# Start of the column-term matmuls in the tile-by-tile blocks of the first product on the tensor engine

A Trainium2 kernel in raw Bass, reviewed for correctness before it was run.

## The reference

~~~python
import numpy as np
import jax
import jax.numpy as jnp
def _softmax(x, axis=-1):
    return jax.nn.softmax(x, axis=axis)
def _gelu(x):
    return jax.nn.gelu(x, approximate=True)
def _silu(x):
    return jax.nn.silu(x)
def _sigmoid(x):
    return jax.nn.sigmoid(x)
def _layernorm(x, axis=-1, eps=1e-05):
    m = jnp.mean(x, axis=axis, keepdims=True)
    v = jnp.var(x, axis=axis, keepdims=True)
    return (x - m) / jnp.sqrt(v + eps)
def _scatter_add(tgt, idx, src, axis=0):
    return tgt.at[idx].add(src)
def _segment_sum(src, seg, n):
    return jax.ops.segment_sum(src, seg, n)
kernel_name = 'mk_xattn_ffn_d1_seqx_r2_a8d380'
def setup_inputs(seed: int=0):
    np.random.seed(seed)
    _w = jnp.asarray
    def _rec_inputs():
        import jax
        import jax.numpy as jnp
        _rk = jax.random.key(seed)
        x = -0.000125 + 0.9999 * jax.random.normal(jax.random.fold_in(_rk, 1), (2, 1024, 2048), jnp.float32)
        _lenS = 1024 - jax.random.randint(jax.random.fold_in(_rk, 7), (2,), 0, max(1, 1024 // 4) + 1, jnp.int32)
        _lenS2 = 2048 - jax.random.randint(jax.random.fold_in(_rk, 8), (2,), 0, max(1, 2048 // 4) + 1, jnp.int32)
        _ctx_4096P = jax.random.normal(jax.random.fold_in(_rk, 11), (2, 16, 2048), jnp.float32)
        _ctx_4096c = jax.random.dirichlet(jax.random.fold_in(_rk, 511), 0.3 * jnp.ones((16,), jnp.float32), (2, 2048))
        _ctx_4096t = jnp.einsum('bsk,bkd->bsd', _ctx_4096c, _ctx_4096P)
        _ctx_4096t = _ctx_4096t * jax.lax.rsqrt(jnp.mean(jnp.square(_ctx_4096t)) + 1e-12) * 0.953939
        ctx_4096 = -5.72187e-05 + 0.999849 * (_ctx_4096t + 0.3 * jax.random.normal(jax.random.fold_in(_rk, 611), (2, 2048, 2048), jnp.float32))
        return (x, ctx_4096)
    x, ctx_4096 = _rec_inputs()
    def _L0_xattn_setup():
        import jax, jax.numpy as jnp
        import numpy as np
        QMIN = 0.0
        QMAX = 255.0
        def fake_quant(x, scale, zp):
            s = scale.reshape(())
            z = zp.reshape(())
            q = jnp.clip(jnp.round(x / s + z), QMIN, QMAX)
            return (q - z) * s
        key = jax.random.key(seed)
        k1, k2 = jax.random.split(key)
        B, M, K, N = (4, 1024, 2048, 2048)
        x1 = jax.random.normal(k1, (B, M, K), dtype=jnp.float32)
        x2 = jax.random.normal(k2, (B, K, N), dtype=jnp.float32)
        x1_scale = jnp.full((1,), 8.0 / 255.0, dtype=jnp.float32)
        x1_zp = jnp.full((1,), 128.0, dtype=jnp.float32)
        x2_scale = jnp.full((1,), 8.0 / 255.0, dtype=jnp.float32)
        x2_zp = jnp.full((1,), 128.0, dtype=jnp.float32)
        return {'x1': x1, 'x2': x2, 'x1_scale': x1_scale, 'x1_zp': x1_zp, 'x2_scale': x2_scale, 'x2_zp': x2_zp}
    _L0_xattn_all = _L0_xattn_setup()
    _L0_xattn_in = {k: v for k, v in _L0_xattn_all.items() if k in ('x1_scale', 'x1_zp', 'x2_scale', 'x2_zp')}
    del _L0_xattn_all
    def _L0_ffn_setup():
        import jax, jax.numpy as jnp
        import numpy as np
        B, T, D_IN, D_OUT = (8, 1024, 2048, 2048)
        N_LORAS, RANK = (16, 32)
        SCALING = 1.0
        key = jax.random.key(seed)
        ks = jax.random.split(key, 8)
        std = 1.0 / D_IN ** 0.5
        x = jax.random.normal(ks[0], (B, T, D_IN), dtype=jnp.float32)
        idx = jax.random.randint(ks[1], (B,), 0, N_LORAS)
        gate = jax.nn.one_hot(idx, N_LORAS, dtype=jnp.float32)
        kernel = jax.random.normal(ks[2], (D_IN, D_OUT), dtype=jnp.float32) * std
        bias = jnp.zeros((D_OUT,), dtype=jnp.float32)
        lora_A = jax.random.normal(ks[3], (N_LORAS, RANK, D_IN), dtype=jnp.float32) * std
        lora_B = jax.random.normal(ks[4], (N_LORAS, D_OUT, RANK), dtype=jnp.float32) * 0.01
        lora_A_shared = jax.random.normal(ks[5], (RANK, D_IN), dtype=jnp.float32) * std
        lora_B_shared = jax.random.normal(ks[6], (D_OUT, RANK), dtype=jnp.float32) * 0.01
        return {'x': x, 'gate': gate, 'kernel': kernel, 'bias': bias, 'lora_A': lora_A, 'lora_B': lora_B, 'lora_A_shared': lora_A_shared, 'lora_B_shared': lora_B_shared}
    _L0_ffn_all = _L0_ffn_setup()
    _L0_ffn_in = {k: v for k, v in _L0_ffn_all.items() if k in ('gate', 'kernel', 'bias', 'lora_A', 'lora_B', 'lora_A_shared', 'lora_B_shared')}
    del _L0_ffn_all
    return {'x': x, 'ctx_4096': ctx_4096, 'L0_xattn_x1_scale': _L0_xattn_in['x1_scale'], 'L0_xattn_x1_zp': _L0_xattn_in['x1_zp'], 'L0_xattn_x2_scale': _L0_xattn_in['x2_scale'], 'L0_xattn_x2_zp': _L0_xattn_in['x2_zp'], 'L0_ffn_gate': _L0_ffn_in['gate'], 'L0_ffn_kernel': _L0_ffn_in['kernel'], 'L0_ffn_bias': _L0_ffn_in['bias'], 'L0_ffn_lora_A': _L0_ffn_in['lora_A'], 'L0_ffn_lora_B': _L0_ffn_in['lora_B'], 'L0_ffn_lora_A_shared': _L0_ffn_in['lora_A_shared'], 'L0_ffn_lora_B_shared': _L0_ffn_in['lora_B_shared']}
def reference(x, ctx_4096, L0_xattn_x1_scale, L0_xattn_x1_zp, L0_xattn_x2_scale, L0_xattn_x2_zp, L0_ffn_gate, L0_ffn_kernel, L0_ffn_bias, L0_ffn_lora_A, L0_ffn_lora_B, L0_ffn_lora_A_shared, L0_ffn_lora_B_shared):
    import jax
    import jax.numpy as jnp
    def _L0_xattn_ref(x1, x2, x1_scale, x1_zp, x2_scale, x2_zp):
        import jax, jax.numpy as jnp
        import numpy as np
        QMIN = 0.0
        QMAX = 255.0
        def fake_quant(x, scale, zp):
            s = scale.reshape(())
            z = zp.reshape(())
            q = jnp.clip(jnp.round(x / s + z), QMIN, QMAX)
            return (q - z) * s
        q1 = fake_quant(x1, x1_scale, x1_zp)
        q2 = fake_quant(x2, x2_scale, x2_zp)
        return jnp.matmul(q1, q2)
    def _L0_ffn_ref(x, gate, kernel, bias, lora_A, lora_B, lora_A_shared, lora_B_shared):
        import jax, jax.numpy as jnp
        import numpy as np
        B, T, D_IN, D_OUT = (8, 1024, 2048, 2048)
        N_LORAS, RANK = (16, 32)
        SCALING = 1.0
        base_out = jnp.matmul(x, kernel) + bias
        b = gate.shape[0]
        x_flat = x.reshape(b, -1, x.shape[-1])
        A_eff = jnp.einsum('bn,nri->bri', gate, lora_A)
        B_eff = jnp.einsum('bn,nor->bor', gate, lora_B)
        Ax = jnp.einsum('bri,bti->btr', A_eff, x_flat)
        delta_flat = jnp.einsum('bor,btr->bto', B_eff, Ax)
        Ax_s = jnp.einsum('ri,bti->btr', lora_A_shared, x_flat)
        delta_flat = delta_flat + jnp.einsum('or,btr->bto', lora_B_shared, Ax_s)
        delta = delta_flat.reshape(x.shape[:-1] + (kernel.shape[-1],))
        return base_out + (SCALING * delta).astype(base_out.dtype)
    x = x + _L0_xattn_ref(_layernorm(x, axis=-1), ctx_4096, L0_xattn_x1_scale, L0_xattn_x1_zp, L0_xattn_x2_scale, L0_xattn_x2_zp)
    x = x + _L0_ffn_ref(_layernorm(x, axis=-1), L0_ffn_gate, L0_ffn_kernel, L0_ffn_bias, L0_ffn_lora_A, L0_ffn_lora_B, L0_ffn_lora_A_shared, L0_ffn_lora_B_shared)
    return x
_drawn_inputs = setup_inputs
def setup_inputs(seed=0):
    import zlib
    import numpy as np
    out = dict(_drawn_inputs(seed))
    spreads = {'L0_ffn_bias': (0.0, 2.0)}
    factors = {'L0_ffn_gate': 8.0,
     'L0_ffn_lora_A': 8.0,
     'L0_ffn_lora_B': 8.0,
     'L0_ffn_lora_A_shared': 29.247,
     'L0_ffn_lora_B_shared': 29.643,
     'L0_ffn_kernel': 8.0}
    for name, (base, spread) in spreads.items():
        noise = np.random.default_rng([zlib.crc32(name.encode()), seed]).standard_normal(out[name].shape)
        drawn = base * np.exp(spread * noise) if base else spread * noise
        out[name] = jnp.asarray(drawn.astype(out[name].dtype))
    for name, factor in factors.items():
        out[name] = (out[name] * factor).astype(out[name].dtype)
    return out
~~~

## The kernel before

This version passed the check below.

Parts that the change does not touch are left out, as marked.

~~~python
from contextlib import ExitStack
import concourse.bass as bass
from concourse import mybir
F32 = mybir.dt.float32
F16 = mybir.dt.float16
BF16 = mybir.dt.bfloat16
I32 = mybir.dt.int32
I16 = mybir.dt.int16
ALU = mybir.AluOpType
ACT = mybir.ActivationFunctionType
AX = mybir.AxisListType
RED = bass.bass_isa.ReduceOp
P = 128
ROUND = 1.5 * 2.0 ** 23
CENTRE = 127.0
ONES = 2.0 ** 5
COL_SCALE = 2.0 ** -16
EPS = 1e-5
Y_SCALE = 2.0 ** 9
A_TOP = 2.0 ** 3
P_SCALE = 2.0 ** -9
W_TOP = 2.0 ** 13
TINY = 2.0 ** -40
EXPONENT = 0x7F800000
def build(nc, x, ctx_in, par, w, bias, lora_a, lora_b, lora_as, lora_bs, out):
    NBATCH, TOK, D = x.shape
    KT = D // P
    TILES = TOK // P
    NW = 512
    NBLK = D // NW
    NG = 4
    GU = KT // NG
    NGATE = par.shape[1] - 4
    RANK = lora_bs.shape[0]
    NQ = lora_a.shape[2]
    GPB = NGATE // NBATCH
    GT = TOK // GPB
    TPG = GT // P
    RQ = RANK // NQ
    GQ = RQ * NGATE
    R2 = 2 * RANK
    ag_scratch = nc.dram_tensor("ag_scratch", (P, NGATE, KT, RANK), F32, kind="Internal").ap()
    a_scratch = nc.dram_tensor("a_scratch", (NGATE, P, KT, 2 * R2), F16, kind="Internal").ap()
    q_scratch = nc.dram_tensor("q_scratch", (TILES, P, D), BF16, kind="Internal").ap()
    bg_scratch = nc.dram_tensor("bg_scratch", (RANK, NGATE, D), F32, kind="Internal").ap()
# ... lines 46 to 51 left out
    with ExitStack() as es:
        def sb(name, shape, dt):
            return es.enter_context(nc.sbuf_tensor(name, shape, dt))
        def sem(name):
            return es.enter_context(nc.semaphore(name))
# ... lines 57 to 69 left out
        psum = es.enter_context(nc.psum_tensor("psum", [P, 8, NW], F32))
# ... lines 71 to 83 left out
        KC = KT // NBLK
# ... lines 85 to 113 left out
        RC = sc[:, 30:38]
        RSUM0 = 38
        RSUM = sc[:, RSUM0:RSUM0 + TILES]
        MV = sc[:, 46:48]
        WMX = sc[:, 48:48 + NG]
        CW0, CB0, INVS0 = 52, 56, 70
        def of_block(first, j):
            return sc[:, first + j:first + j + 1] if isinstance(j, int) else sc[:, bass.ds(j + first, 1)]
        BMX = sc[:, 60:60 + NBLK + 1]
        MV2 = sc[:, 80:84].rearrange("p (i m) -> p i m", i=2)
        VEPS2, ROOT2, RSTD2, T2 = [sc[:, 84 + 2 * i:86 + 2 * i] for i in range(4)]
        SCALE1, SHIFT1 = 92, 96
        AMX = sc[:, 112:112 + 4]
        NEG_HALF = sc[:, 104:106]
        def pair_cols(first, p):
            return sc[:, first + 2 * (p % 2):first + 2 * (p % 2) + 2]
        def tile_col(first, t):
            return sc[:, first + t % 4:first + t % 4 + 1]
        stage_in = [sem("stage_in0"), sem("stage_in1")]
        act_conv = sem("act_conv")
# ... lines 134 to 200 left out
        X_USES = NBLK * NG
        PER_B = X_USES + NBLK * (NG + 2)
        MAXED = 2
# ... lines 204 to 238 left out
        CB = TILES - 1
        ax_bank = [TILES - 1, TILES - 2, 0, 1]
        LNB = 3
        LNL = LNB * (NBLK - 2)
        saved_by = [LNB - LNB // 2, LNB // 2]
        SAVED = [(NBLK - 2) * n + (TILES - LNL) // 2 for n in saved_by]
# ... lines 245 to 248 left out
        BLOCK_IN = MAXED // 2 + NG // 2 + 4
        block = es.enter_context(nc.Block())
        @block.sync
        def _(sp):
# ... lines 253 to 264 left out
            def load_ctx(b, j, gs):
                for g in gs:
                    i = grp1(b, j, g)
                    if j or g >= 2:
                        sp.wait_ge(act_conv, act1(b, j, g) - 1)
                    elif b:
# ... lines 271 to 525 left out
        def _(act):
# ... lines 527 to 564 left out
            def conv_ctx(b, j, g, n_in):
                i = grp1(b, j, g)
                act.wait_ge(stage_in[i % 2], n_in)
                if b or j >= 2:
                    act.wait_ge(*ctx_freed(b, j, g))
                act.activation(ring_i[:, g, j % 2, :, :], stage[:, i % 2, :, :], ACT.Relu, bias=Z2, scale=IS2).then_inc(act_conv, 1)
# ... lines 571 to 665 left out
            ctx_block(0, 0, [0])
            relu_rows(2)
            relu_rows(3)
            ctx_block(0, 0, [1])
            sum_rows(0)
            ctx_block(0, 0, [2])
            relu_rows(4)
            sum_rows(1)
            relu_rows(5)
            ctx_block(0, 0, [3])
            sum_rows(2)
            sum_rows(3)
            relu_rows(6)
            relu_rows(7)
            sum_rows(4)
            sum_rows(5)
            for b in range(NBATCH):
                def column(j):
                    n = b * NBLK + j
                    act.wait_ge(csum_full, n + 1)
                    if b and j < 2:
                        act.wait_ge(biased, b * NBLK * TILES)
                    act.activation(col_parts[:, n % 2, :], psum[:, CB, :], ACT.Copy, scale=D1).then_inc(col_hi, 1)
                def row_terms(first, last):
                    for t in range(TILES):
                        v = x2[:, t, first * NW:last * NW]
                        act.activation(v, v, ACT.Identity, bias=RC[:, t:t + 1]).then_inc(with_row, 1)
                if b == 0:
                    act.wait_ge(gmat_in, 1)
                    column(0)
                    sum_rows(6)
                    sum_rows(7)
                    act.wait_ge(rows_ready, b + 1)
                    row_terms(0, 1)
                    ctx_block(b, 1, [0, 1])
                    for k in range(2 * KC):
                        a_eff_out(k)
                    ctx_block(b, 1, [2])
                    for k in range(2 * KC, 3 * KC):
                        a_eff_out(k)
                    ctx_block(b, 1, [3])
                    for k in range(3 * KC, KT):
                        a_eff_out(k)
                    for n in range(8):
                        b_eff_out(n)
                    row_terms(1, NBLK)
                else:
                    act.wait_ge(rows_ready, b + 1)
                    ctx_block(b, 1, [0])
                    column(0)
                    ctx_block(b, 1, [1])
                    act.wait_ge(res_in[0], 16)
                    row_terms(0, 1)
                    ctx_block(b, 1, [2, 3])
                for j in range(1, NBLK):
                    if j < NBLK - 1:
                        ctx_block(b, j + 1, [0])
                    column(j)
                    if j < NBLK - 1:
                        ctx_block(b, j + 1, [1])
                    if b:
                        act.wait_ge(res_in[j], 16)
                        row_terms(j, j + 1)
                    if j == 1:
                        shared_hi(b)
                        gate_hi(b, 0)
                        gate_hi(b, 1)
                    if j < NBLK - 1:
                        ctx_block(b, j + 1, [2, 3])
                    if j == 1:
                        gate_hi(b, 2)
                        gate_hi(b, 3)
                def norm2_rows(t):
                    split_hi(b, t)
                    if t + 1 < TILES:
                        root(b, 1, t + 1)
                root(b, 1, 0)
                split_hi(b, 0)
                root(b, 1, 1)
                w_groups(b, 0, [0, 1])
                split_hi(b, 1)
                root(b, 1, 2)
                w_groups(b, 0, [2, 3])
                norm2_rows(2)
                norm2_rows(3)
                product_p(b, 0)
                b_groups(b, 0)
                for t in (4, 5, 6, 7):
                    norm2_rows(t)
                product_p(b, 1)
                product_p(b, 2)
                w_groups(b, 1, [0, 1])
                product_p(b, 3)
                w_groups(b, 1, [2, 3])
                b_groups(b, 1)
                with act.Fori(2, NBLK) as j:
                    if b + 1 < NBATCH:
                        for i in range(LNB):
                            h = i % 2
                            quantise_next(b + 1, (j - 2) * LNB + i, h,
                                          (j - 2) * (16 * saved_by[h]) + 16 * (TILES + i // 2))
                    w_groups(b, j, range(NG))
                    b_groups(b, j)
                if b + 1 < NBATCH:
                    for t in range(LNL, TILES):
                        quantise_next(b + 1, t, t % 2, turns1(b + 1, t % 2) - 32)
                    ctx_block(b + 1, 0)
        @block.tensor
        def _(pe):
            def bank_free(k, t):
                if not (isinstance(k, int) and k == 0):
                    pe.wait_ge(evicted, (k - 1) * TILES + t + 1)
            def group1(j, t, g):
                for u in range(GU):
                    k = g * GU + u
                    last = pe.matmul(psum[:, t, :], lhs_q[:, k, t * P:(t + 1) * P], ring_q[:, g, j % 2, u, :],
                                     start=(k == 0), stop=False)
                if g < NG - 1 and t == TILES - 1:
                    last.then_inc(ring_free, 1)
            def ring_ready(b, j, g):
                pe.wait_ge(converted, grp1(b, j, g) + 1)
            def column_sum(b, j):
                n = b * NBLK + j
                if n:
                    pe.wait_ge(summed, n)
                    bank_free(blk(b, 0, j), CB)
                    if n == 1:
                        pe.wait_ge(be_out, 8)
                    pe.matmul(psum[:, CB, :], ones[:, :], qfold[:, n % 2, :], start=True, stop=True).then_inc(csum_full, 1)
                else:
                    pe.wait_ge(pats, 6)
                    for g in range(NG):
                        for u in range(GU):
                            last = pe.matmul(psum[:, CB, :], ones_b[:, :], ring_q[:, g, 0, u, :],
                                             start=(g == 0 and u == 0), stop=(g == NG - 1 and u == GU - 1))
                    last.then_inc(csum_full, 1)
            def column_term(b, j, tiles):
                n = b * NBLK + j
                pe.wait_ge(col_ready, n + 1)
                for t in tiles:
                    pe.matmul(psum[:, t, :], ones[:, :], col_parts[:, n % 2, :], start=False, stop=True).then_inc(psum_full, 1)
            def tile_start(b, j, t):
                if j == 0:
                    if b:
                        pe.wait_ge(turned[t % 2], turns1(b, t))
                    else:
                        pe.wait_ge(q_turned[t], 16)
                bank_free(blk(b, 0, j), t)
                if b == 0 and j == 1:
                    pe.wait_ge(be_out, t + 1)
            def a_effective(c):
                pe.wait_ge(gmat_in, 1)
                pe.wait_ge(la_in[c], 16)
                for kk in range(KC):
                    bank = (c * KC + kk) % TILES
                    if c < 2:
                        pe.wait_ge(evicted, bank + 1)
                    else:
                        pe.wait_ge(pa_act, (c - 2) * KC + kk + 1)
                    for q in range(NQ):
                        last = pe.matmul(psum[:, bank, q * GQ:(q + 1) * GQ], la_slot(c)[:, q, kk * P:(kk + 1) * P], gmat,
                                         start=True, stop=True)
                    last.then_inc(pa_full, 1)
            def b_effective(n):
                c = n // 2
                if n % 2 == 0:
                    pe.wait_ge(lb_in[c], 16)
                pe.wait_ge(pa_act, 2 * KC + n + 1)
                for h in range(2):
                    last = pe.matmul(psum[:, n, :], g_pad[:, (1 - h) * GQ:(3 - h) * GQ], lb_slot(c)[:, 2 * (n % 2) + h, :],
                                     start=(h == 0), stop=(h == 1))
                last.then_inc(be_full, 1)
            def first_block():
                half = TILES // 2
                for g in range(NG):
                    ring_ready(0, 0, g)
                    for t in range(half):
                        if g == 0:
                            tile_start(0, 0, t)
                        group1(0, t, g)
                column_sum(0, 0)
                for t in range(half, TILES):
                    tile_start(0, 0, t)
                    for g in range(NG):
                        group1(0, t, g)
                    column_term(0, 0, range(half + 1) if t == half else [t])
                for c in range(NBLK):
                    a_effective(c)
                for n in range(8):
                    b_effective(n)
            def first_by_tile(b, j):
                tail = 2 if j == NBLK - 1 else 0
                for t in range(TILES - tail):
                    tile_start(b, j, t)
                    for g in range(NG):
                        if t == 0:
                            ring_ready(b, j, g)
                        group1(j, t, g)
                    if t == (0 if j else 2):
                        column_sum(b, j)
                    first = 1 if tail else TILES // 2 - 1
                    if t >= first:
                        column_term(b, j, range(t + 1) if t == first else [t])
                if tail:
                    for t in range(TILES - tail, TILES):
                        tile_start(b, j, t)
                    for g in range(NG):
                        for t in range(TILES - tail, TILES):
                            group1(j, t, g)
                    column_term(b, j, range(TILES - tail, TILES))
            def base(b, t, j, k, gi):
                bank_free(k, t)
                for g in range(NG):
                    if t == 0:
                        pe.wait_ge(converted, gi + g + 1)
                    base_group(t, g)
            def last_bases(k):
                for t in (TILES - 2, TILES - 1):
                    bank_free(k, t)
                for g in range(NG):
                    for t in (TILES - 2, TILES - 1):
                        base_group(t, g)
            def base_group(t, g):
                for u in range(GU):
                    kk = g * GU + u
                    hi = lhs[:, 0, kk, t * P:(t + 1) * P]
                    lo = lhs[:, 1, kk, t * P:(t + 1) * P]
                    pe.matmul(psum[:, t, :], hi, ring[:, g, 0, u, :], start=(kk == 0), stop=False)
                    pe.matmul(psum[:, t, :], hi, ring[:, g, 1, u, :], start=False, stop=False)
                    last = pe.matmul(psum[:, t, :], lo, ring[:, g, 0, u, :], start=False, stop=False)
                if g == NG - 1:
                    last.then_inc(base_done, 1)
                elif t == TILES - 1:
                    last.then_inc(ring_free, 1)
            def delta(t):
                g, c = t // TPG, t % TPG * P
                pe.matmul(psum[:, t, :], p_st[:, g, 0, c:c + P], b_st[:, g, :], start=False, stop=False)
                pe.matmul(psum[:, t, :], p_st[:, g, 1, c:c + P], b_st[:, g, :], start=False,
                          stop=True).then_inc(psum_full, 1)
            def lora_in(b, g):
                bank = ax_bank[g]
                pe.wait_ge(a_in, 16 * (b * GPB + g + 1))
                k = blk(b, 1, 0)
                pe.wait_ge(evicted, (k - 1) * TILES + bank + 1 if g < 2 else k * TILES + bank + 1)
                for kk in range(KT):
                    for h in range(2):
                        last = pe.matmul(psum[:, bank, 0:GT], a_st[:, kk, :], lhs[:, h, kk, g * GT:(g + 1) * GT],
                                         start=(kk == 0 and h == 0), stop=(kk == KT - 1 and h == 1))
                last.then_inc(ax_done, 1)
            for b in range(NBATCH):
                if b == 0:
                    first_block()
                for j in range(0 if b else 1, NBLK):
                    first_by_tile(b, j)
                k = blk(b, 1, 0)
                def tile_in(t):
                    pe.wait_ge(turned[0], turns2(b, t, 0))
                    pe.wait_ge(turned[1], turns2(b, t, 1))
                def base0_pair():
                    for t in range(2):
                        tile_in(t)
                        bank_free(k, t)
                    for g in range(NG):
                        pe.wait_ge(converted, grp_w(b, 0, g) + 1)
                        for t in range(2):
                            base_group(t, g)
                def base0(t):
                    tile_in(t)
                    base(b, t, 0, k, grp_w(b, 0, 0))
                def delta0(t):
                    if t == 0:
                        pe.wait_ge(converted, grp_b(b, 0, 1) + 1)
                    if t % TPG == 0:
                        pe.wait_ge(p_ready, b * GPB + t // TPG + 1)
                    delta(t)
                base0_pair()
                lora_in(b, 0)
                base0(2)
                base0(3)
                lora_in(b, 1)
                delta0(0)
                base0(4)
                delta0(1)
                base0(5)
                delta0(2)
                lora_in(b, 2)
                base0(6)
                delta0(3)
                tile_in(7)
                lora_in(b, 3)
                base0(7)
                for t in range(4, TILES):
                    delta0(t)
                with pe.Fori(1, NBLK) as j:
                    for t in range(TILES - 2):
                        base(b, t, j, j + blk(b, 1, 0), grp_w(b, j, 0))
                        if t == 2:
                            pe.wait_ge(converted, grp_b(b, j, 1) + 1)
                        if t >= 2:
                            delta(t - 2)
                    delta(TILES - 4)
                    delta(TILES - 3)
                    last_bases(j + blk(b, 1, 0))
                    delta(TILES - 2)
                    delta(TILES - 1)
        @block.vector
        def _(dve):
            steps = [0]
            def then(ins, lap=None):
                steps[0] += 1
                ins.then_inc(chain, 1)
                dve.wait_ge(chain, steps[0] if lap is None else lap + steps[0])
            dve.wait_ge(par_in, 16)
            then(dve.memset(ROUND_BACK, -(ROUND + CENTRE)))
            then(dve.reciprocal(IS1, S1))
            then(dve.reciprocal(IS2, S2))
            then(dve.tensor_tensor(S12, S1, S2, ALU.mult))
            then(dve.tensor_scalar(T0, Z1, -1.0, CENTRE, ALU.mult, ALU.add))
            then(dve.tensor_scalar(T1, Z2, -1.0, CENTRE, ALU.mult, ALU.add))
            then(dve.tensor_scalar(D1, T0, COL_SCALE, None, ALU.mult))
            then(dve.tensor_tensor(D2S, T1, S12, ALU.mult))
            dve.tensor_scalar(KD, T0, D2S, float(D), ALU.mult, ALU.mult).then_inc(consts, 1)
            dve.wait_ge(consts, 1)
            def lora_pattern():
                dve.wait_ge(pats, 4)
                then(dve.tensor_reduce(eye, ident.rearrange("p (n r) -> p r n", r=RQ), AX.X, ALU.add))
                dve.tensor_tensor(gmat.rearrange("p (r g) -> p r g", g=NGATE),
                                  eye.unsqueeze(2).to_broadcast([P, RQ, NGATE]),
                                  gate_p.unsqueeze(1).to_broadcast([P, RQ, NGATE]), ALU.mult).then_inc(gmat_in, 1)
            def statistics(tiles, lap=None, first=0):
                for c, part in list(enumerate(tiles))[first:]:
                    last = dve.bn_stats(stats[:, 0, c, :], part)
                then(last, lap)
                if lap is not None:
                    dve.sem_inc(go_dve, 1)
                then(dve.bn_aggr(MV, stats[:, 0, :, :]), lap)
                dve.tensor_scalar(VEPS, MV[:, 1:2], EPS, None, ALU.add).then_inc(var_ready, 1)
            def inverse_root(m, factor, lap=None):
                dve.wait_ge(rooted, m + 1)
                then(dve.reciprocal(RSTD, ROOT), lap)
                then(dve.tensor_scalar(T0, RSTD, RSTD, VEPS, ALU.mult, ALU.mult), lap)
                then(dve.tensor_scalar(T0, T0, -0.5, 1.5, ALU.mult, ALU.add), lap)
                then(dve.tensor_scalar(RSTD, RSTD, T0, factor, ALU.mult, ALU.mult), lap)
            def norm_next(b, t, lap=None):
                dve.wait_ge(x_in[0], t * 16 + 16 * (1 + 1))
                statistics([xn[:, c * NW:(c + 1) * NW] for c in range(NBLK)], lap)
                inverse_root(t + norm_no(b, 0, 0), 1.0, lap)
                dve.tensor_scalar(xn[:, :], xn[:, :], MV[:, 0:1], RSTD, ALU.subtract, ALU.mult).then_inc(normed, 1)
                dve.wait_ge(relued, t + TILES * b + 1)
                dve.tensor_scalar(xn[:, :], xn[:, :], 255.0, ROUND, ALU.min, ALU.add).then_inc(rounded, 1)
            def stats1(t):
                dve.wait_ge(x_in[t], 16)
                for c in range(NBLK):
                    last = dve.bn_stats(stats[:, t % 2, c, :], x2[:, t, c * NW:(c + 1) * NW])
                then(last)
            def variance_pair(p):
                for i in range(2):
                    then(dve.bn_aggr(MV2[:, i, :], stats[:, i, :, :]))
                dve.tensor_scalar(VEPS2, MV2[:, :, 1], EPS, None, ALU.add).then_inc(pair_var, 1)
            def scale_pair(p):
                dve.wait_ge(pair_var, p + 1)
                dve.wait_ge(pair_root, p + 1)
                then(dve.tensor_tensor(T2, ROOT2, ROOT2, ALU.mult))
                then(dve.tensor_tensor(T2, T2, VEPS2, ALU.mult))
                then(dve.tensor_scalar(T2, T2, -0.5, 1.5, ALU.mult, ALU.add))
                scale, shift = pair_cols(SCALE1, p), pair_cols(SHIFT1, p)
                then(dve.scalar_tensor_tensor(out=scale, in0=ROOT2, scalar=IS1, in1=T2, op0=ALU.mult, op1=ALU.mult))
                then(dve.tensor_tensor(T2, MV2[:, :, 0], scale, ALU.mult))
                dve.tensor_scalar(shift, T2, -1.0, Z1, ALU.mult, ALU.add).then_inc(normed, 1)
                dve.wait_ge(normed, p + 1)
            def round1(t):
                dve.wait_ge(relued, t + 1)
                dve.tensor_scalar(q_slots[t % 4], q_ints[t % 4], 255.0, -CENTRE, ALU.min, ALU.add).then_inc(rounded, 1)
            def row_terms(b):
                dve.wait_ge(q_rows, (b + 1) * TILES)
                dve.tensor_scalar(RC, RSUM, D2S, KD, ALU.mult, ALU.add).then_inc(rows_ready, 1)
            def column_low(b, j):
                n = b * NBLK + j
                v = col_parts[P // 2:P, n % 2, :]
                dve.wait_ge(col_hi, n + 1)
                dve.scalar_tensor_tensor(out=v, in0=psum[P // 2:P, CB, :], scalar=D1[P // 2:P, :], in1=v,
                                         op0=ALU.mult, op1=ALU.subtract).then_inc(col_ready, 1)
            def ctx_group(b, j, g):
                dve.wait_ge(act_conv, act1(b, j, g) + 1)
                dve.tensor_scalar(ring_q[:, g, j % 2, :, :], ring_i[:, g, j % 2, :, :], 255.0, -CENTRE,
                                  ALU.min, ALU.add).then_inc(converted, 1)
                if b or j:
                    add_group(b, j, g)
            def add_group(b, j, g):
                n = b * NBLK + j
                m = n - 1
                if g:
                    dve.wait_ge(converted, grp1(b, j, g) + 1)
                    if n == 1 and g == 1:
                        for h in range(2):
                            dve.wait_ge(q_turned[TILES - 2 + h], 16)
                    if g > 1:
                        dve.wait_ge(grouped, m * (NG - 1) + g - 1)
                    dve.tensor_tensor(qsum4, ring_q[:, 0, j % 2, :, :] if g == 1 else qsum4, ring_q[:, g, j % 2, :, :],
                                      ALU.add).then_inc(grouped, 1)
                if g == NG - 1:
# ... lines 1067 to 1088 left out
            def early_stats2(b, t):
                dve.wait_ge(evicted, blk(b, 0, NBLK - 2) * TILES + t + 1)
                for c in range(NBLK - 1):
                    dve.bn_stats(stats[:, t % 2, c, :], x2[:, t, c * NW:(c + 1) * NW])
            def late_stats2(b, t, first=NBLK - 1):
                dve.wait_ge(evicted, blk(b, 0, NBLK - 1) * TILES + t + 1)
                for c in range(first, NBLK):
                    last = dve.bn_stats(stats[:, t % 2, c, :], x2[:, t, c * NW:(c + 1) * NW])
                then(last)
# ... lines 1098 to 1238 left out
            SCALE_STEPS = 7
# ... lines 1240 to 1281 left out
            LAP = 6 * LNB + SCALE_STEPS
# ... lines 1283 to 1391 left out
_INS = (("x", "x"), ("ctx_in", "ctx_4096"),
# ... lines 1393 to 1395 left out
def kernel(**inputs):
# ... lines 1397 to 1408 left out
    for short, name in _INS:
        if short == "par":
            small = [_np.asarray(inputs[n]).reshape(1) for n in name]
            a = _np.concatenate([_np.tile(_np.concatenate(small), (128, 1)),
# ... lines 1413 to 1417 left out
        args[short] = nc.dram_tensor(f"in_{short}", a.shape, _mybir.dt.from_np(a.dtype), kind="ExternalInput").ap()
    shape = tuple(arrays["in_x"].shape)
    args["out"] = nc.dram_tensor("out", shape, _mybir.dt.float32, kind="ExternalOutput").ap()
# ... lines 1421 to 1423 left out
~~~

## The change

In the first product, each block's PSUM banks are finished by a rank-one column term. That term is added by `column_term` once the column sum has been through ScalarE and VectorE. The change starts these finishing matmuls after the second tile in every block that `first_by_tile` handles. Before, only the last block started there and the others waited for the fourth tile. Earlier `psum_full` increments let eviction begin sooner and give the next block its banks earlier.

~~~diff
--- before.py
+++ after.py
@@ -862,9 +862,9 @@
                             ring_ready(b, j, g)
                         group1(j, t, g)
                     if t == (0 if j else 2):
                         column_sum(b, j)
-                    first = 1 if tail else TILES // 2 - 1
+                    first = 1 if b or j else 0
                     if t >= first:
                         column_term(b, j, range(t + 1) if t == first else [t])
                 if tail:
                     for t in range(TILES - tail, TILES):
~~~

## The check

The check is the build for the chip, then a run in the instruction-level simulator with its race detector on. The run must end, and the outputs must be finite and agree with the reference within bounds. The ways it can end:

A. it passes
B. a data race: two accesses to the same memory (SBUF, PSUM or DRAM) that nothing orders, a PSUM bank conflict among them
C. a semaphore race: a wait that different increments can meet, or an increment or clear that is not ordered with a wait and can change what the wait sees
D. deadlock or hang: instructions wait on each other for ever, whether the build finds the cycle, the simulator stops, or the run times out
E. NaN or inf turns up in an output or on the way
F. wrong values: finite, but they differ from the reference by more than the check allows
G. a read of memory that was never written or still holds another tile's data, or an access out of bounds
H. the build refuses the kernel: no space, an operand or instruction that the hardware rules do not allow, or a check of the builder such as low-precision accumulation
I. the chip stops the program with an error

## The review, before the run

**Sizes.** NBATCH = 2, D = 2048, TOK = 1024, so TILES = 8, NBLK = 4 and CB = 7. `first_by_tile` runs for (b, j) = (0,1), (0,2), (0,3), (1,0), (1,1), (1,2) and (1,3). The pair (0,0) goes to `first_block`, so `first = 1 if b or j else 0` is 1 in every call. The old value was 1 for j = 3 and 3 otherwise. Calls with j = 0, 1 and 2 change.

**Column-term chain.** For block n = b·NBLK + j there are four links:
- PE: `column_sum` increments `csum_full` to n+1.
- ACT: `column(j)` waits `csum_full, n + 1` and increments `col_hi`.
- DVE: `column_low` waits `col_hi, n + 1` and increments `col_ready`.
- PE: `column_term` waits `col_ready, n + 1`.

The chain begins and ends on PE, which runs one in-order instruction stream. `column_sum` must therefore be issued before `column_term` of the same block.

**Blocks with j ≥ 1.** `if t == (0 if j else 2)` places the sum at t = 0 and the term now comes at t = 1, so the order holds.
- At t = 0 the sum already waits `bank_free(..., CB)`, which covers eviction of the whole previous block. Tiles 1 to 7 add no new wait on eviction.
- For n = 1 the sum also waits `be_out, 8` before t = 1.
- What ACT issues directly before `column(j)`, for j = 1 and 2, is conversion of group 0 of block j+1 into the other ring half. That half was freed by block j−1, so it needs nothing from PE tiles 2 or 3.
- The j = 3 call already used this order in the version that passed.

**Block (1,0), n = 4.** This is the place that deserves the least trust.
- t = 0: `tile_start`, four `group1` calls, no sum (it waits for t = 2), and no term because 0 < 1.
- t = 1: `tile_start`, four `group1` calls, still no sum. Then `t >= first` holds and `column_term(1, 0, range(2))` issues `pe.wait_ge(col_ready, 5)`.
- t = 2: `column_sum(1, 0)` would be issued here.

Blocks n = 0..3 have raised `csum_full`, `col_hi` and `col_ready` to 4 each. The fifth `csum_full` increment can only come from `column_sum(1, 0)`. The visible tensor program has no other producer of it, and that matmul lies behind the wait for `col_ready` ≥ 5.

ACT stops in `column(0)` of batch 1 at `act.wait_ge(csum_full, n + 1)`, that is 5. DVE stops at `col_hi` ≥ 5 in `column_low(1, 0)`. PE waits for DVE, DVE for ACT, and ACT for a matmul PE has not issued. The cycle does not depend on timing.

The old `first` was 3 for j = 0, which put the term one tile after the sum at t = 2. The late sum and the late term belonged together, and only one of them moved.

**PSUM.** In the blocks that do run, `column_term` writes banks 0 and 1 with `start=False`, after their `group1` chains opened with `start=(k == 0)`. The sum's bank 7 is read by ACT and DVE before `col_ready`, and tile 7 starts after that wait. An early eviction of bank 0 touches a different bank from the tile PE is filling. No conflict is added.

**Counts.** `column_term` still covers tiles 0..7 once per block: range(2) then single tiles, plus the tail pair for j = 3. `psum_full` gets 8 increments per block in the same order. `col_parts[:, n % 2, :]` keeps its alternation.

**Races, values, build.** No operand, shape, dtype or address changes and no wait is removed. Blocks n = 1 and 2 only run the same ordered work earlier. Nothing should be reported before the stall, and numerics are not reached.

A: 2%, B: 1%, C: 1%, D: 94%, E: 0%, F: 1%, G: 0%, H: 1%, I: 0%.

Forecast: D.

## The result

The version deadlocked.

~~~text
DeadlockException: Deadlock detected!
simulate(): machine quiescent with 12 timeline(s) still parked — deadlock:
  core 0 I-1574: parked on SemWait { wait: SyncWait { sync_type: semaphore, id: 186, ant_name: Some("csum_full"), wait_mode: sem_ge_imm, wait_value: Some(5), wait_reg: None }, receive_overhead_ns: 4 }
  core 0 I-332: parked on SemWait { wait: SyncWait { sync_type: semaphore, id: 102, ant_name: Some("act_conv"), wait_mode: sem_ge_imm, wait_value: Some(46), wait_reg: None }, receive_overhead_ns: 0 }
  core 0 I-3650: parked on DeviceAcquire { device: Engine { engine: PE, component: WAIT_STAGE }, role: OTHER, parts: DeviceParts { mask: 65535, mode: 0 } }
  core 0 I-3650: parked on SemWait { wait: SyncWait { sync_type: semaphore, id: 190, ant_name: Some("col_ready"), wait_mode: sem_ge_imm, wait_value: Some(5), wait_reg: None }, receive_overhead_ns: 29 }
  core 0 I-3651: parked on DeviceAcquire { device: Engine { engine: PE, component: WAIT_STAGE }, role: OTHER, parts: DeviceParts { mask: 65535, mode: 0 } }
  core 0 I-3653: parked on DeviceAcquire { device: Engine { engine: PE, component: WAIT_STAGE }, role: OTHER, parts: DeviceParts { mask: 65535, mode: 0 } }
  core 0 I-6449: parked on SemWait { wait: SyncWait { sync_type: semaphore, id: 189, ant_name: Some("col_hi"), wait_mode: sem_ge_imm, wait_value: Some(5), wait_reg: None }, receive_overhead_ns: 7 }
  core 0 I-6451: parked on DeviceAcquire { device: Engine { engine: DVE, component: WAIT_STAGE }, role: OTHER, parts: DeviceParts { mask: 65535, mode: 0 } }
  core 0 I-6453: parked on DeviceAcquire { device: Engine { engine: DVE, component: WAIT_STAGE }, role: OTHER, parts: DeviceParts { mask: 65535, mode: 0 } }
  core 0 I-6455: parked on DeviceAcquire { device: Engine { engine: DVE, component: WAIT_STAGE }, role: OTHER, parts: DeviceParts { mask: 65535, mode: 0 } }
  core 0 I-863: parked on SemWait { wait: SyncWait { sync_type: semaphore, id: 171, ant_name: Some("a_lo"), wait_mode: sem_ge_imm, wait_value: Some(7), wait_reg: None }, receive_overhead_ns: 8 }
  Core 0: DVE waits for ACT, ACT waits for PE, PE waits for DVE.
  The program has branches, so an instruction said to be still to come may never run.
  Core 0: DVE is stuck at I-6449 (TensorScalarPtr, kernel.py:1046): col_hi (Sem189) is 4 and must be >= 5. ACT I-1575 (Activation, kernel.py:688) would add 1, but comes 1 instruction after I-1574, where ACT is stuck; 3 more instructions would add to it.
[cut]
~~~

## The repair

A later version passed the same check. Against the failing version:

~~~diff
--- before.py
+++ after.py
@@ -857,19 +857,19 @@
                 tail = 2 if j == NBLK - 1 else 0
                 for t in range(TILES - tail):
                     tile_start(b, j, t)
                     for g in range(NG):
                         if t == 0:
                             ring_ready(b, j, g)
                         group1(j, t, g)
                     if t == (0 if j else 2):
                         column_sum(b, j)
-                    first = 1 if b or j else 0
+                    first = 1 if j else TILES // 2 - 1
                     if t >= first:
                         column_term(b, j, range(t + 1) if t == first else [t])
                 if tail:
                     for t in range(TILES - tail, TILES):
                         tile_start(b, j, t)
                     for g in range(NG):
                         for t in range(TILES - tail, TILES):
                             group1(j, t, g)
                     column_term(b, j, range(TILES - tail, TILES))
~~~

## Why

**Sizes.** From the reference and `NW = 512`: NBATCH is 2, TILES is 8 and NBLK is 4. `first_by_tile` runs for `j in range(0 if b else 1, NBLK)`, so (0,0) never reaches it. In every call that does happen, `first = 1 if b or j else 0` gives 1.

**The fault.** Two lines of `first_by_tile` set the order on the tensor engine. `if t == (0 if j else 2):` issues `column_sum`. `if t >= first:` issues `column_term`. For j = 1, 2, 3 the sum comes at t = 0 and the term at t = 1. For j = 0, which here means only (1,0), the sum stays at t = 2 while the term moves from t = 3 to t = 1.

**Code order in block (1,0), n = 4.**
- PE: at t = 1, `column_term` does `pe.wait_ge(col_ready, n + 1)`, that is 5. The matmul of `column_sum` that increments `csum_full` for n = 4 comes later, at t = 2.
- ACT: `column(0)` does `act.wait_ge(csum_full, n + 1)`, again 5, and only then the activation that increments `col_hi`.
- DVE: `column_low` does `dve.wait_ge(col_hi, n + 1)`, again 5, and only then the operation that increments `col_ready`.

Each link adds one per block, so the four blocks of batch 0 leave each semaphore at 4. PE therefore waits for DVE, DVE for ACT, and ACT for a matmul that PE has not reached. No timing avoids this.

**The report.** It shows `csum_full` parked with value 5, `col_ready` with 5 and `col_hi` with 5, and states "DVE waits for ACT, ACT waits for PE, PE waits for DVE." It says `col_hi` "is 4 and must be >= 5". One activation just past ACT's stuck instruction would add 1, and "3 more instructions would add to it". That makes four, one for each block of batch 1, which fits a stall at the first of them.

**The repair.** One expression changes: `first = 1 if j else TILES // 2 - 1`. For j = 0 it gives 3, one tile after the sum. For j of 1 or more it gives 1, also one tile after the sum. The producer again precedes the wait in PE's stream, so the cycle is gone; this is a cure and does not merely quiet the check. No other line differs. The early start for j = 1 and 2 stays in the repaired version, which passed, so that part of the change had nothing to do with the deadlock.

**Not settled.** The waits on `act_conv` (46) and `a_lo` (7) are probably engines held up behind the cycle. The part of the report shown does not name their engines, and the code that uses `a_lo` is left out. The value of `csum_full` at the stall is not printed; 4 is counted from the code. Moving `column_sum` for j = 0 to t = 0 or 1 instead is not run.

## On a chip

Yes, it would hang on a chip: the cycle lies in the program's own semaphore waits, and the Trainium skill "Debugging Trainium Hangs" lists an unsatisfiable set of semaphore waits as a cause of kernel hangs, seen as a timeout of the execute. "TensorE: Matmul & The Clock Gate" adds that matmuls stay in program order, so the later sum matmul could not overtake the waiting one. This rests on those pages and the code; it was not run on a chip.

## The review in hindsight

The review was right. The deciding step was to treat j = 0 apart from j of 1 or more and to set `if t == (0 if j else 2)` beside the new `first`: "no sum (it waits for t = 2)" against a term at t = 1. It then counted the semaphores to 4 and named the cycle PE, DVE, ACT at value 5, which the report repeats for `csum_full`, `col_hi` and `col_ready`.

One supporting step was weaker than its wording. For blocks with j ≥ 1 it states that the other ring half "was freed by block j−1, so it needs nothing from PE tiles 2 or 3". The definition behind `ctx_freed` is left out, so this was inferred. The repaired version keeps the early start for j = 1 and 2 and passed, which supports the conclusion.

## What to carry to other kernels

When a wait is moved earlier in one engine's stream, find the instruction in that same stream that begins the chain through the other engines, and check that it still comes first. Do this for each value of every condition that places either one: here the producer's tile depended on `j`, while the new position of the wait did not. An order that already works in one block type, as for j = 3 here, proves nothing for a type whose producer sits elsewhere.
